# A change to a kernel

A Trainium2 kernel in raw Bass. Each change is traced through the code before it is run; then its result is given, and at the end why.

## The inputs

The reference program's inputs, by name, type and shape:

~~~text
x: float32 [3125, 256]
src: int32 [50000]
dst: int32 [50000]
edge_attr_16: float32 [50000, 16]
L0_gnn_mW1: float32 [528, 512]
L0_gnn_mb1: float32 [512]
L0_gnn_mW2: float32 [512, 256]
L0_gnn_mb2: float32 [256]
L0_gnn_uW1: float32 [512, 512]
L0_gnn_ub1: float32 [512]
L0_gnn_uW2: float32 [512, 256]
L0_gnn_ub2: float32 [256]
L1_gnn_W1: float32 [256, 256]
L1_gnn_b1: float32 [256]
L1_gnn_W2: float32 [256, 256]
L1_gnn_b2: float32 [256]
L1_gnn_W3: float32 [256, 256]
L1_gnn_b3: float32 [256]
~~~

## The kernel

This version passes the check below. Parts that the changes do not touch are left out, as marked.

~~~python
from contextlib import ExitStack
import concourse.bass as bass
from concourse import mybir
P = 128
ALU = mybir.AluOpType
ACT = mybir.ActivationFunctionType
AX = mybir.AxisListType
F32 = mybir.dt.float32
BF16 = mybir.dt.bfloat16
I32 = mybir.dt.int32
N = 3125
E = 50000
D = 256
HID = 512
EF = 16
NW = -(-N // P)
NPAD = NW * P
TAIL = N - (NW - 1) * P
EPS = 1e-5
CH = 7
COLS = 392
# ... lines 22 to 24 left out
BINS = NW + 1
NT = -(-E // P) + NW
LT = NT + 2
HALVES = COLS // (2 * CH)
# ... lines 29 to 34 left out
def blocks(eng, count, unroll, lo, hi, body):
    for i in range(lo):
        for j in range(unroll):
            body(i, j)
    with eng.Fori(lo, hi) as i:
        for j in range(unroll):
            body(i, j)
    for i in range(hi, -(-count // unroll)):
        for j in range(unroll):
            if i * unroll + j < count:
                body(i, j)
def inside(i, j, unroll, n):
    return not isinstance(i, int) or 0 <= i * unroll + j < n
def windows(nc, eng, tile_map, i, lag, unroll):
    first, skip, n = i * unroll - lag, 0, unroll
# ... lines 50 to 64 left out
    def sb(self, name, shape, dt=F32):
        return self.stack.enter_context(self.nc.sbuf_tensor(name, shape, dt))
    def ps(self, name, shape, dt=F32):
        return self.stack.enter_context(self.nc.psum_tensor(name, shape, dt))
    def sem(self, name):
        return self.stack.enter_context(self.nc.semaphore(name))
class Chain:
    def __init__(self, eng, sem):
        self.eng, self.sem, self.n = eng, sem, 0
    def __call__(self, ins):
        self.n += 1
        ins.then_inc(self.sem, 1)
        self.eng.wait_ge(self.sem, self.n)
def sort_and_embed(nc, io, dr, keep):
    with ExitStack() as stack:
        g = Names(nc, stack)
        key = [g.sb(f"key{n}", [P, COLS], I32) for n in range(2)]
        key_hi = g.sb("key_hi", [P, COLS], I32)
        key_lo_w = g.sb("key_lo", [P, LT], I32)
        key_lo = key_lo_w[:, 0:COLS]
# ... lines 85 to 91 stand in the diff
        posi, pos_lo = key_hi, key_lo
        row_src = g.sb("row_src", [P, COLS], I32)
        tot = g.sb("tot", [P, BINS])
# ... lines 95 to 106 stand in the diff
            "p (s t w) -> p s t w", s=2, t=CH)
        ring_i = ring[:, :, :, :].rearrange("p s t w -> p (s t w)").bitcast(I32).rearrange(
# ... lines 109 to 111 left out
        FR = 11
# ... lines 113 to 118 left out
        before_m = g.sb("before_m", [P, P])
        ones = g.sb("ones", [P, P])
        onehot_lo = g.sb("onehot_lo", [P, 4, CH, P], BF16)
        stats = g.sb("stats", [P, NW, 6])
        mv = g.sb("mv", [P, NW, 2])
        std = g.sb("std", [P, NW])
        rstd = g.sb("rstd", [P, NW])
        nmr = g.sb("nmr", [P, NW])
# ... lines 127 to 129 left out
        b1 = g.sb("b1", [P, HID])
        vA = g.sb("vA", [P, HID])
        rA = g.sb("rA", [P, HID])
        bst = g.sb("bst", [P, 2, HID])
        we, we_r = vA[0:EF, :], rA[0:EF, :]
        we_part = [bst[0:EF, :, :].rearrange("p s n -> p (s n)").bitcast(BF16)[:, n * HID:(n + 1) * HID]
                   for n in range(3)]
        pA = [g.ps(f"pA{n}", [P, HID]) for n in range(2)]
# ... lines 138 to 144 stand in the diff
        feat_whole = g.sem("feat_whole")
        feat_in = [g.sem(f"feat_in{n}") for n in range(2)]
        w_in = g.sem("w_in")
# ... lines 148 to 151 left out
        filled = g.sem("filled")
        own = g.sem("dve_own")
# ... lines 154 to 159 stand in the diff
        payload = g.sem("payload")
        scattered = [g.sem(f"scattered{n}") for n in range(2)]
# ... lines 162 to 166 left out
        ht_ready = g.sem("ht_ready")
# ... lines 168 to 170 left out
        a_hi = g.sem("a_hi")
        ra_ready = g.sem("ra_ready")
        a_mid = g.sem("a_mid")
        a_lo = g.sem("a_lo")
        b_ready = g.sem("b_ready")
        b_out = [g.sem(f"b_out{n}") for n in range(2)]
        deg_ready = g.sem("deg_ready")
# ... lines 178 to 185 stand in the diff
            sp.wait_ge(keys_set, 2)
            for n, a in enumerate((io["src"], io["dst"])):
                sp.dma_start(key[n][0:FULLP, :], a[0:FULLP * COLS].rearrange("(p t) -> p t", t=COLS)
                             ).then_inc(keys_in, 16)
                sp.dma_start(key[n][FULLP:FULLP + 1, 0:LASTC],
                             a[FULLP * COLS:E].rearrange("(p t) -> p t", p=1)).then_inc(keys_in, 16)
            sp.wait_ge(x_zero, 1)
            sp.dma_start(keep.resid[:, 0:NW - 1, :], io["x"][0:(NW - 1) * P, :].rearrange("(w p) d -> p w d", p=P)
                         ).then_inc(x_in, 16)
# ... lines 195 to 200 left out
            for n in range(LT // FR):
                sp.dma_start(dr.src_list[:, n * FR:(n + 1) * FR, :], fill[:, :, :]).then_inc(filled, 16)
            sp.dma_start(dr.dst_list[:, :, :], fill_d[:, :, :]).then_inc(filled, 16)
            feat_rows = dr.feat.rearrange("(p t) f -> p (t f)", t=COLS)
            def load_feat(i, j):
                s = 2 * i + j
                if not isinstance(i, int) or s >= 2:
                    sp.wait_ge(payload, 14 * (s - 1))
                sp.dma_start(feat[:, j, :, :].rearrange("p t f -> p (t f)"),
                             feat_rows[:, bass.ds(s * 2 * CH * EF, 2 * CH * EF)]).then_inc(feat_in[j], 16)
            def step(i, j):
                load_feat(i, j)
                if inside(i, j - 1, 2, NW):
                    sp.wait_ge(ht_ready, 2 * i + j)
                    sp.dma_start(dr.hT[bass.ds(2 * i + j - 1, 1), :, :].rearrange("w p n -> p (w n)"),
                                 hT[:, (j - 1) % 2, :]).then_inc(ht_out[(j - 1) % 2], 16)
                if inside(i, j - 2, 2, NW):
                    sp.wait_ge(b_ready, 2 * i + j - 1)
# ... lines 219 to 228 stand in the diff
            sp.wait_ge(ht_out[0], 16 * (NW - NW // 2))
            sp.wait_ge(b_out[0], 16 * (NW - NW // 2))
            sp.wait_ge(b_out[1], 16 * (NW // 2))
        @block.gpsimd
        def _(pool):
            turn = g.sem("turn_sort")
            for n in range(2):
                nc.gpsimd.memset(key[n][:, :], PADKEY).then_inc(keys_set, 1)
            nc.gpsimd.memset(keep.resid[:, NW - 1, :], 0.0).then_inc(x_zero, 1)
            nc.gpsimd.iota(iota_i[:, :], [[1, P]], base=0, channel_multiplier=0).then_inc(iota_ready, 1)
            nc.gpsimd.iota(part_i[:, :], [[0, 1]], base=0, channel_multiplier=1).then_inc(iota_ready, 1)
            nc.gpsimd.iota(tile_no[:, :], [[1, NT]], base=0, channel_multiplier=0).then_inc(iota_ready, 1)
# ... lines 241 to 259 left out
        def _(act):
# ... lines 261 to 268 left out
            def step(i, j):
# ... lines 270 to 277 left out
                if inside(i, j - 1, 2, NW):
                    b = (j - 1) % 2
                    act.wait_ge(trh_done, s)
                    if not isinstance(i, int) or s >= 3:
                        act.wait_ge(ab_done, s - 2)
                        act.wait_ge(ht_out[b], 16 * (i + (j - 1) // 2))
# ... lines 284 to 290 stand in the diff
                    if isinstance(i, int) and s == 2:
# ... lines 292 to 298 stand in the diff
        @block.vector
        def _(dve):
            v = nc.vector
            link = Chain(dve, own)
# ... lines 303 to 306 left out
            v.tensor_scalar(keep.ident[:, :], keep.iota[:, :], part[:, 0:1], None, ALU.is_equal).then_inc(consts, 1)
            v.tensor_scalar(keep.ident16[:, :], keep.iota[:, :], part[:, 0:1], None, ALU.is_equal).then_inc(consts, 1)
            v.tensor_scalar(before_m[:, :], keep.iota[:, :], part[:, 0:1], None, ALU.is_gt).then_inc(consts, 1)
# ... lines 310 to 385 stand in the diff
                    if not isinstance(i, int) or s > 0:
# ... lines 387 to 393 left out
                    v.tensor_copy(hi3, e.unsqueeze(2).to_broadcast([P, CH, 3, EF])).then_inc(payload, 1)
                    v.tensor_copy(ring[:, c, :, 0], lo16[0][:, bass.ds(t0, CH)]).then_inc(payload, 1)
                    v.tensor_copy(ring_i[:, c, :, 1], key[1][:, bass.ds(t0, CH)]).then_inc(payload, 1)
                    v.tensor_copy(ring_row[:, c, :], row_src[:, bass.ds(t0, CH)]).then_inc(payload, 1)
                    dve.wait_ge(payload, done + 4)
                    v.tensor_tensor(rest[:, c, :, :], e, f16[:, :, 4:4 + EF], ALU.subtract).then_inc(payload, 1)
                    dve.wait_ge(payload, done + 5)
                    v.tensor_copy(mid2, rest[:, c, :, :].unsqueeze(2).to_broadcast([P, CH, 2, EF])
                                  ).then_inc(payload, 1)
# ... lines 403 to 408 stand in the diff
                        if not isinstance(i, int) or s > 0:
                            dve.wait_ge(hist_done, 4 * s + k - 3)
                        lo = lo16[n][:, bass.ds((2 * s + c) * CH, CH)]
# ... lines 412 to 414 left out
                if inside(i, j - 1, 2, NW):
                    dve.wait_ge(h_ready, s)
                    r = keep.resid[:, bass.ds(s - 1, 1), :].rearrange("p w d -> p (w d)")
                    v.tensor_tensor(r, r, h[:, (j - 1) % 2, :], ALU.add).then_inc(resid_done, 1)
                if inside(i, j - 2, 2, NW):
                    dve.wait_ge(ab_done, s - 1)
                    v.tensor_tensor(vA[:, :], pA[j][:, :], b1[:, :], ALU.add).then_inc(va_ready, 1)
# ... lines 422 to 433 stand in the diff
            dve.wait_ge(sq_ready, 1)
            link(v.reciprocal(keep.dis[:, :], keep.dis[:, :]))
        @block.tensor
# ... lines 437 to 453 stand in the diff
                    last.then_inc(trh_done, 1)
                if inside(i, j - 1, 2, NW):
                    b = (j - 1) % 2
                    pe.wait_ge(ht_ready, s)
# ... lines 458 to 460 left out
                    if isinstance(i, int) and s == 1:
                        pe.wait_ge(w_in, 48)
                    for out, k0 in ((pA[b], 0), (pB[b], 2)):
                        for k in range(2):
                            last = mm(out[:, :], hT[:, b, k * P:(k + 1) * P], w1[:, k0 + k, :],
                                      start=(k == 0), stop=(k == 1))
                    last.then_inc(ab_done, 1)
                for c in range(2):
                    for n in range(2):
                        pe.wait_ge(oh_ready, 4 * s + 2 * c + n + 1)
                        for t in range(CH):
                            first = isinstance(i, int) and s == 0 and c == 0 and t == 0
                            end = isinstance(i, int) and s == HALVES - 1 and c == 1 and t == CH - 1
                            rhs = onehot_hi[n][:, 0:NW, bass.ds((2 * s + c) * CH + t, 1)].rearrange("p b t -> p (b t)")
                            last = mm(pH[n][:, 0:NW], onehot_lo[:, 2 * c + n, t, :], rhs, start=first, stop=end,
# ... lines 476 to 481 stand in the diff
        self.row = g.sb(f"d_row_{name}", [P, 2, LC], I32)
        self.copied = g.sem(f"d_copied_{name}")
        self.out = [g.sem(f"d_out_{name}_{n}") for n in range(2)]
def scatter_pairs(nc, pool, dr, keep, ring, turn, i, k, col0):
# ... lines 486 to 497 left out
        bass.IndirectOffsetOnAxis(ap=ring.row[:, c, k % LC:k % LC + 1], axis=0),
        ring.pair[:, c, k % LC, :], None).then_inc(ring.out[c], 16)
def edge_mlp(nc, io, dr, keep):
    with ExitStack() as stack:
# ... lines 502 to 506 left out
        BR = 8
# ... lines 508 to 514 left out
        turned = g.sb("turned", [P, 2, 2 * P], BF16)
# ... lines 516 to 518 left out
        pT = [g.ps(f"pTurn{n}", [P, 2 * HID], BF16) for n in range(2)]
        pE = [g.ps(f"pEdge{n}", [P, HID]) for n in range(2)]
# ... lines 521 to 523 left out
        b_in = [g.sem(f"b_in{n}") for n in range(BR)]
# ... lines 525 to 535 left out
        def _(sp):
            def step(i, j):
                if j % LC:
                    return
                b = j // LC
                if not isinstance(i, int) or i > 0:
                    sp.wait_ge(pre_ready, T * i + j + LC - T)
                sp.dma_start(rows[:, b, :, :], dr.src_list[:, bass.ds(T * i + j, LC), :]).then_inc(rows_in[b], 16)
            blocks(sp, NT, T, 1, LAST, step)
        @block.gpsimd
        def _(pool):
            turn = g.sem("turn_edge")
            def step(i, j):
                if j % LC == 0:
                    pool.wait_ge(rows_in[j // LC], 16 * (i + 1))
                if not isinstance(i, int) or i > 0 or j >= BR:
                    pool.wait_ge(pre_ready, T * i + j - BR + 1)
                hold(pool, turn)
                nc.gpsimd.indirect_dma_start(
                    brow[:, j % BR, :], None, dr.B,
                    bass.IndirectOffsetOnAxis(ap=rows_i[:, j // LC, j % LC, 1:2], axis=0)).then_inc(b_in[j % BR], 16)
# ... lines 557 to 569 left out
        def _(pe):
            mm = nc.tensor.matmul
            win = {}
            def step(i, j):
# ... lines 574 to 584 left out
                if inside(i, j - 1, T, NT):
                    b = (j - 1) % 2
                    pe.wait_ge(turn_copied, t)
                    if not isinstance(i, int) or t >= 3:
                        pe.wait_ge(pre_ready, t - 2)
# ... lines 590 to 596 stand in the diff
                    pe.wait_ge(hid_ready, t - 1)
                    if not isinstance(i, int) or t >= 4:
                        pe.wait_ge(s_added, t - 3)
                    mm(pN[j % 2][:, :], oh32[:, (j - 2) % 4, :], hid[:, j % 2, :], start=True, stop=True
# ... lines 601 to 604 left out
            def step(i, j):
                t = T * i + j
                if inside(i, j, T, NT):
                    act.wait_ge(turn_done, t + 1)
                    if not isinstance(i, int) or t >= 2:
                        act.wait_ge(edge_done, t - 1)
                    nc.scalar.copy(turned[:, j % 2, 0:P], pT[j % 2][:, 0:P])
                    nc.scalar.copy(turned[0:EW, j % 2, P:2 * P], pT[j % 2][0:EW, P:2 * P]).then_inc(turn_copied, 1)
                if inside(i, j - 1, T, NT):
                    b = (j - 1) % 2
                    act.wait_ge(pre_ready, t)
                    if not isinstance(i, int) or t >= 3:
                        act.wait_ge(node_done, t - 2)
                    nc.scalar.activation(hid[:, b, :], pre[:, b, :], ACT.Relu).then_inc(hid_ready, 1)
# ... lines 619 to 652 left out
def node_mlp(nc, io, dr, keep):
    with ExitStack() as stack:
# ... lines 655 to 657 left out
        uw2 = g.sb("uw2", [P, 4, D])
        mb2 = g.sb("mb2", [P, D])
        ub2 = g.sb("ub2", [P, D])
        ub1 = g.sb("ub1", [P, 4])
        hT = g.sb("hT3", [P, 2, D])
        pairs = PairRing(g, "node")
        turn = g.sem("turn_node")
        s_win = g.sb("s_win", [P, 2, HID])
        sT = g.sb("sT", [P, 2, HID])
        agg = g.sb("agg", [P, 2, D])
        aggT = g.sb("aggT", [P, 2, D])
        uT = g.sb("uT", [P, 2, HID])
        xm = g.sb("xm", [P, D])
        stats = g.sb("stats3", [P, NW, 6])
        mv = g.sb("mv3", [P, NW, 2])
        std = g.sb("std3", [P, NW])
        pS = [g.ps(f"pS3_{n}", [P, HID]) for n in range(2)]
# ... lines 675 to 678 left out
        w_in = g.sem("w_in3")
# ... lines 680 to 693 left out
        own = g.sem("own3")
        var_ready = g.sem("var_ready3")
        std_ready = g.sem("std_ready3")
        def walk(eng, body):
            blocks(eng, NW + 4, 2, 3, NW // 2, body)
# ... lines 699 to 709 left out
            def step(i, j):
                if inside(i, j, 2, NW):
                    s = 2 * i + j
                    if not isinstance(i, int) or s >= 2:
                        sp.wait_ge(u_done, s - 1)
                    sp.dma_start(hT[:, j, :], dr.hT[bass.ds(s, 1), :, :].rearrange("w p n -> p (w n)")
                                 ).then_inc(h_in[j], 16)
            walk(sp, step)
        @block.gpsimd
        def _(pool):
            first = 8 * (NT // 16 - 1)
# ... lines 721 to 729 left out
        def _(pe):
            mm = nc.tensor.matmul
            pe.wait_ge(w_in, 16 * 9)
            def step(i, j):
# ... lines 734 to 770 left out
                if inside(i, j, 2, NW):
# ... lines 772 to 774 left out
                    for k in range(4):
                        last = nc.tensor.transpose(pS[j][:, k * P:(k + 1) * P],
# ... lines 777 to 780 left out
        def _(act):
            def step(i, j):
                s = 2 * i + j
                looped = not isinstance(i, int)
                if inside(i, j - 3, 2, NW):
# ... lines 786 to 789 left out
                    for m in range(4):
                        nc.scalar.activation(uT[:, b, m * P:(m + 1) * P], pU[b][:, m * P:(m + 1) * P], ACT.Relu,
                                             bias=ub1[:, m:m + 1]).then_inc(u_ready, 1)
# ... lines 793 to 807 left out
        def _(dve):
# ... lines 809 to 839 left out
            v.tensor_scalar(std[:, :], mv[:, :, 1], EPS, None, ALU.add).then_inc(var_ready, 1)
            dve.wait_ge(std_ready, 1)
            link(v.reciprocal(keep.rstd[:, :], std[:, :]))
            link(v.scalar_tensor_tensor(out=keep.nmr[:, :], in0=mv[:, :, 0], scalar=-1.0, in1=keep.rstd[:, :],
                                        op0=ALU.mult, op1=ALU.mult))
def project(nc, io, dr, keep, layer):
    with ExitStack() as stack:
        g = Names(nc, stack)
# ... lines 848 to 853 stand in the diff
        pY = [g.ps(f"pY_{layer}_{n}", [P, HID]) for n in range(2)]
        w_in = g.sem(f"w_in_{layer}")
        z_ready = g.sem(f"z_ready_{layer}")
        h_ready = g.sem(f"h_ready_{layer}")
        tr_done = g.sem(f"tr_done_{layer}")
        ht_ready = g.sem(f"ht_ready_{layer}")
        y_done = g.sem(f"y_done_{layer}")
        y_ready = g.sem(f"y_ready_{layer}")
        y_out = g.sem(f"y_out_{layer}")
        pairs_in = g.sem(f"pairs_in_{layer}")
        def walk(eng, body):
            blocks(eng, NW + 3, 2, 2, NW // 2, body)
        block = stack.enter_context(nc.Block())
        @block.sync
        def _(sp):
# ... lines 869 to 874 stand in the diff
                s = 2 * i + j
                if inside(i, j - 3, 2, NW):
                    sp.wait_ge(y_ready, s - 2)
                    sp.dma_start(dr.Y[bass.ds((s - 3) * P, P), :], keep.acc[:, bass.ds((s - 3) * D, D)]
                                 ).then_inc(y_out, 16)
            walk(sp, step)
            sp.wait_ge(y_out, 16 * NW)
            if layer == 1:
                sp.wait_ge(pairs_in, 16)
# ... lines 884 to 890 stand in the diff
                if layer > 1 and inside(i, j, 2, NW):
                    if looped or s >= 2:
                        dve.wait_ge(h_ready, s - 1)
# ... lines 894 to 899 stand in the diff
                                    keep.dis[:, bass.ds(s - 3, 1)], None, ALU.mult).then_inc(y_ready, 1)
            walk(dve, step)
        @block.scalar
        def _(act):
            def step(i, j):
                s = 2 * i + j
                looped = not isinstance(i, int)
                if inside(i, j, 2, NW):
                    if looped or s >= 2:
                        act.wait_ge(tr_done, s - 1)
                    if layer == 1:
                        nc.scalar.activation(h[:, j, :], keep.resid[:, bass.ds(s, 1), :].rearrange("p w d -> p (w d)"),
                                             ACT.Relu, bias=keep.nmr[:, bass.ds(s, 1)],
                                             scale=keep.rstd[:, bass.ds(s, 1)]).then_inc(h_ready, 1)
                    else:
                        act.wait_ge(z_ready, s + 1)
                        nc.scalar.activation(h[:, j, :], z[:, j, :], ACT.Gelu_apprx_tanh).then_inc(h_ready, 1)
                if inside(i, j - 1, 2, NW):
                    b = (j - 1) % 2
                    act.wait_ge(tr_done, s)
                    if looped or s >= 3:
                        act.wait_ge(y_done, s - 2)
                    nc.scalar.copy(hT[:, b, :], pT[b][:, 0:D]).then_inc(ht_ready, 1)
# ... lines 923 to 929 stand in the diff
                if inside(i, j, 2, NW):
                    pe.wait_ge(h_ready, s + 1)
                    if looped or s >= 2:
                        pe.wait_ge(ht_ready, s - 1)
                    for k in range(2):
                        last = nc.tensor.transpose(pT[j][:, k * P:(k + 1) * P], h[:, j, k * P:(k + 1) * P],
                                                   keep.ident[:, :])
                    last.then_inc(tr_done, 1)
                if inside(i, j - 1, 2, NW):
                    b = (j - 1) % 2
                    pe.wait_ge(ht_ready, s)
                    if looped or s >= 3:
                        pe.wait_ge(y_ready, s - 2)
                    for k in range(2):
                        last = nc.tensor.matmul(pY[b][:, 0:D], hT[:, b, k * P:(k + 1) * P], w[:, k, :],
                                                start=(k == 0), stop=(k == 1))
                    last.then_inc(y_done, 1)
            walk(pe, step)
def spread(nc, io, dr, keep, layer):
    with ExitStack() as stack:
        g = Names(nc, stack)
        R = GATHERS
# ... lines 952 to 955 left out
        index_ready = g.sem(f"index_ready_{layer}")
        oh_ready = g.sem(f"oh_ready_{layer}")
        rows_in = keep.rows_in
        before = 16 * (NT // R) * (layer - 1)
        node_done = g.sem(f"node_done_{layer}")
        added = g.sem(f"added_{layer}")
        pairs_i = keep.pairs_i
        LAST = NT // R - 1
        block = stack.enter_context(nc.Block())
        @block.gpsimd
        def _(pool):
            turn = g.sem(f"turn_{layer}")
            def step(i, j):
                t = R * i + j
                if j % 2 == 0:
                    pool.wait_ge(index_ready, (R // 2) * i + j // 2 + 1)
                if not isinstance(i, int) or t >= R:
                    pool.wait_ge(node_done, t - R + 1)
                hold(pool, turn)
                nc.gpsimd.indirect_dma_start(
                    rows[:, j, :], None, dr.Y,
                    bass.IndirectOffsetOnAxis(ap=index[:, j // 2, j % 2:j % 2 + 1], axis=0)).then_inc(rows_in[j], 16)
# ... lines 978 to 980 left out
            def step(i, j):
                t = R * i + j
                pe.wait_ge(oh_ready, t + 1)
                pe.wait_ge(rows_in[j], 16 * i + (16 + before))
                if not isinstance(i, int) or t >= 4:
                    pe.wait_ge(added, t - 3)
                nc.tensor.matmul(pN[j % 4][:, 0:D], onehot[:, j, :], rows[:, j, :], start=True, stop=True
                                 ).then_inc(node_done, 1)
            blocks(pe, NT, R, 1, LAST, step)
        @block.vector
        def _(dve):
            v = nc.vector
            win = {}
            def step(i, j):
                t = R * i + j
                if j == 0:
                    win.clear()
                    win.update(windows(nc, dve, keep.dst_map, i, R, R))
                if inside(i, j - R, R, NT):
                    dve.wait_ge(node_done, t - R + 1)
                    if not isinstance(i, int) or t > R:
                        dve.wait_ge(added, t - R)
                    sw = keep.acc[:, bass.ds(win[j] * D, D)]
                    v.tensor_tensor(sw, sw, pN[j % 4][:, 0:D], ALU.add).then_inc(added, 1)
                if inside(i, j, R, NT):
                    v.tensor_scalar(onehot[:, j, :], keep.iota[:, :], keep.pairs[:, bass.ds(t, 1), 1:2].rearrange(
                        "p t w -> p (t w)"), None, ALU.is_equal).then_inc(oh_ready, 1)
                    if j % 2:
                        v.tensor_copy(index[:, j // 2, :], pairs_i[:, bass.ds(t - 1, 2), 0]).then_inc(index_ready, 1)
            blocks(dve, NT + R, R, 2, NT // R, step)
# ... lines 1011 to 1025 stand in the diff
                sp.dma_start(out[w * P:w * P + n, :], keep.resid[0:n, w, :]).then_inc(stored, 16)
            sp.wait_ge(stored, 16 * NW)
# ... lines 1028 to 1040 stand in the diff
    dr, keep = Store(), Store()
    with ExitStack() as stack:
        g = Names(nc, stack)
        dr.src_list = nc.dram_tensor("src_list", [P, LT, ROW], F32).ap()
        dr.dst_list = nc.dram_tensor("dst_list", [P, LT, 2], F32).ap()
        dr.feat = nc.dram_tensor("feat_rows", [COLS * P, EF], F32).ap()
        dr.hT = nc.dram_tensor("hT_rows", [NW, P, D], F32).ap()
        dr.B = nc.dram_tensor("B_rows", [NPAD, HID], F32).ap()
        dr.Y = nc.dram_tensor("Y_rows", [NPAD, D], F32).ap()
        keep.resid = g.sb("resid", [P, NW, D])
        keep.iota = g.sb("iota", [P, P])
        keep.iota16 = g.sb("iota16", [P, P], BF16)
        keep.ident = g.sb("ident", [P, P])
        keep.ident16 = g.sb("ident16", [P, P], BF16)
        keep.dis = g.sb("dis", [P, NW])
        keep.deg_src = g.sb("deg_src", [P, NW])
        keep.rstd = g.sb("rstd_k", [P, NW])
        keep.nmr = g.sb("nmr_k", [P, NW])
        keep.src_map = g.sb("src_map", [1, NT], I32)
# ... lines 1060 to 1066 stand in the diff
            keep.pair_flat = pair
            keep.pair = keep.pair_w[:, 0:COLS, :]
            keep.pair_i = pair[:, :].bitcast(I32).rearrange("p (t w) -> p t w", w=2)[:, 0:COLS, :]
# ... lines 1070 to 1075 left out
        keep.acc = g.sb("acc", [P, NW * D])
        pairs = g.sb("pairs", [P, LT * 2])
        keep.pairs = pairs[:, :].rearrange("p (t w) -> p t w", w=2)
        keep.pairs_i = pairs[:, :].bitcast(I32).rearrange("p (t w) -> p t w", w=2)
        keep.rows_in = [g.sem(f"y_rows_in_{n}") for n in range(GATHERS)]
        for layer in (1, 2, 3):
# ... lines 1082 to 1087 left out
def kernel(**inputs):
# ... lines 1089 to 1093 left out
    arrays, io = {}, {}
    for name in _INS:
        a = _np.ascontiguousarray(inputs[name])
        arrays[f"in_{name}_dram"] = a
        io[name] = nc.dram_tensor(f"in_{name}_dram", a.shape, _mybir.dt.from_np(a.dtype), kind="ExternalInput").ap()
# ... lines 1099 to 1102 left out
~~~

## The check

Each version is built for the chip and then run in the instruction-level simulator with its race detector on. The run must end, and the outputs must be finite and agree with the reference within bounds. A version can fail by a data race, a semaphore race, a deadlock, NaN or inf, wrong values, a read of memory that it has not written, or a refusal by the build. The simulator fills memory that was never written with NaN and refuses most reads of bytes that still belong to an earlier tile.

## Change 1, to the kernel above

~~~diff
--- before.py
+++ after.py
@@ -85,7 +85,7 @@
         hi16 = g.sb("hi16", [P, COLS], BF16)
         lo16 = [g.sb(f"lo16_{n}", [P, COLS], BF16) for n in range(2)]
         onehot_hi = [g.sb(f"onehot_hi{n}", [P, BINS, COLS], BF16) for n in range(2)]
-        count = keep.A[:, :, :].rearrange("p s n -> p (s n)")[:, 0:2 * BINS * COLS].bitcast(F32)
+        count = keep.A[:, 3 * NW * HID - 2 * BINS * COLS:3 * NW * HID].bitcast(F32)
         count3 = count.rearrange("p (b t) -> p b t", b=BINS)
         posf_w = g.sb("posf", [P, LT])
         posf = posf_w[:, 0:COLS]
@@ -95,12 +95,14 @@
         before = g.sb("before", [P, BINS])
         tiles_i = g.sb("tiles_i", [P, NW], I32)
         tiles_f = g.sb("tiles_f", [P, NW])
-        tiles_end = g.sb("tiles_end", [P, NW])
+        tiles_end = [g.sb(f"tiles_end{n}", [P, NW]) for n in range(2)]
+        end_diag = g.sb("end_diag", [NW, NW])
+        end_col = g.sb("end_col", [NW, 1])
         start = g.sb("start", [P, BINS])
         offset = g.sb("offset", [P, BINS])
-        tile_no = key_lo_w[0:1, 0:NT]
-        tile_nof = g.sb("tile_nof", [1, NT])
-        tile_win = posf_w[0:1, 0:NT]
+        tile_no = key_lo_w[:, 0:NT]
+        tile_nof = g.sb("tile_nof", [P, NT])
+        ended = posf_w[0:NW - 1, 0:NT]
         feat = g.sb("feat", [P, 2, 2 * CH, EF])
         ring = g.sb("ring", [P, 2, CH, ROW])
         ring16 = ring[:, :, :, :].rearrange("p s t w -> p (s t w)").bitcast(BF16).rearrange(
@@ -138,7 +140,8 @@
         pB = [g.ps(f"pB{n}", [P, HID]) for n in range(2)]
         pT = [g.ps(f"pT{n}", [P, HID]) for n in range(2)]
         pH = [g.ps(f"pH{n}", [P, HID]) for n in range(2)]
-        pS = [pT[0], pT[1]]
+        sum_before, sum_all = pT[1][:, 0:BINS], pT[1][:, 32:32 + BINS]
+        PLACE = 3
         keys_set = g.sem("keys_set")
         keys_in = g.sem("keys_in")
         x_in = g.sem("x_in")
@@ -154,6 +157,9 @@
         consts = g.sem("consts")
         tot_ready = g.sem("tot_ready")
         sums_done = g.sem("sums_done")
+        sums_used = g.sem("sums_used")
+        end_ready = g.sem("end_ready")
+        map_done = g.sem("map_done")
         var_ready = g.sem("var_ready")
         std_ready = g.sem("std_ready")
         ln_ready = g.sem("ln_ready")
@@ -178,8 +184,10 @@
         sq_ready = g.sem("sq_ready")
         we_parts = g.sem("we_parts")
         we_out = g.sem("we_out")
+        def a_part(w, k):
+            return keep.A[:, bass.ds(w * (3 * HID) + k * HID, HID)]
         def walk(eng, body):
-            blocks(eng, HALVES, 2, 2, NW // 2, body)
+            blocks(eng, HALVES, 2, 3, NW // 2, body)
         block = stack.enter_context(nc.Block())
         @block.sync
         def _(sp):
@@ -219,10 +227,10 @@
                     sp.dma_start(dr.B[bass.ds((2 * i + j - 2) * P, P), :], bst[:, j % 2, :]
                                  ).then_inc(b_out[j % 2], 16)
             sp.wait_ge(feat_whole, 48)
+            walk(sp, step)
             sp.wait_ge(we_parts, 1)
             for s, which in enumerate((0, 1, 2, 0, 1, 0)):
                 sp.dma_start(keep.we[s * EF:(s + 1) * EF, :], we_part[which][:, :]).then_inc(we_out, 16)
-            walk(sp, step)
             sp.wait_ge(we_out, 16 * SPLITS)
             for q in ht_out:
                 sp.wait_ge(q, 16 * (NW // 2))
@@ -284,7 +292,7 @@
                     nc.scalar.copy(hT[:, b, :], pT[b][:, 0:D]).then_inc(ht_ready, 1)
                 if inside(i, j - 2, 2, NW):
                     act.wait_ge(va_ready, s - 1)
-                    nc.scalar.copy(keep.A[:, 0, bass.ds((s - 2) * HID, HID)], vA[:, :]).then_inc(a_hi, 1)
+                    nc.scalar.copy(a_part(s - 2, 0), vA[:, :]).then_inc(a_hi, 1)
                     act.wait_ge(ab_done, s - 1)
                     if not isinstance(i, int) or s >= 4:
                         act.wait_ge(b_out[j], 16 * (i - 1))
@@ -292,7 +300,7 @@
                         act.wait_ge(we_out, 16 * SPLITS)
                     nc.scalar.copy(bst[:, j, :], pB[j][:, :]).then_inc(b_ready, 1)
                     act.wait_ge(ra_ready, s - 1)
-                    nc.scalar.copy(keep.A[:, 1, bass.ds((s - 2) * HID, HID)], rA[:, :]).then_inc(a_mid, 1)
+                    nc.scalar.copy(a_part(s - 2, 1), rA[:, :]).then_inc(a_mid, 1)
             walk(act, step)
             act.wait_ge(deg_ready, 2)
             nc.scalar.activation(keep.dis[:, :], keep.dis[:, :], ACT.Sqrt).then_inc(sq_ready, 1)
@@ -310,76 +318,82 @@
             v.memset(ones[:, :], 1.0).then_inc(consts, 1)
             v.tensor_copy(tile_nof[:, :], tile_no[:, :]).then_inc(consts, 1)
             dve.wait_ge(consts, 6)
-            def positions(n, row, tile_map):
+            def many(count, op):
+                for b in range(count):
+                    op(b).then_inc(own, 1)
+                link.n += count
+                dve.wait_ge(own, link.n)
+            def find_bins(n):
                 link(v.tensor_scalar(key_hi[:, :], key[n][:, :], 7, None, ALU.arith_shift_right))
                 link(v.tensor_scalar(key_lo[:, :], key[n][:, :], P - 1, None, ALU.bitwise_and))
                 link(v.tensor_copy(hi16[:, :], key_hi[:, :]))
                 link(v.tensor_copy(lo16[n][:, :], key_lo[:, :]))
-                for b in range(BINS):
-                    last = v.tensor_scalar(onehot_hi[n][:, b, :], hi16[:, :], float(b), None, ALU.is_equal)
-                    if b < BINS - 1:
-                        last.then_inc(own, 1)
-                        link.n += 1
-                link(last)
-                flat = onehot_hi[n][:, :, :].rearrange("p b t -> p (b t)")
-                link(v.tensor_tensor_scan(count, flat, flat, 0.0, ALU.add, ALU.max))
-                ends = count3[:, :, COLS - 1]
-                link(v.tensor_copy(tot[:, :], ends))
-                link(v.tensor_tensor(tot[:, 1:BINS], tot[:, 1:BINS], count3[:, 0:BINS - 1, COLS - 1], ALU.subtract))
-                v.tensor_copy(tot[:, 0:1], tot[:, 0:1]).then_inc(tot_ready, 1)
+                many(BINS, lambda b: v.tensor_scalar(onehot_hi[n][:, b, :], hi16[:, :], float(b), None, ALU.is_equal))
+            def count_bins(n, b0, b1):
+                flat = onehot_hi[n][:, b0:b1, :].rearrange("p b t -> p (b t)")
+                first = count[:, b0 * COLS - 1:b0 * COLS] if b0 else 0.0
+                link(v.tensor_tensor_scan(count[:, b0 * COLS:b1 * COLS], flat, flat, first, ALU.add, ALU.max))
+            def total_bins(n):
+                link(v.tensor_copy(tot[:, :], count3[:, :, COLS - 1]))
+                v.tensor_tensor(tot[:, 1:BINS], tot[:, 1:BINS], count3[:, 0:BINS - 1, COLS - 1], ALU.subtract
+                                ).then_inc(tot_ready, 1)
+            def start_bins(n):
                 dve.wait_ge(sums_done, n + 1)
-                link(v.tensor_scalar(tiles_i[:, :], pS[1][:, 0:NW], float(P - 1), None, ALU.add))
+                link(v.tensor_scalar(tiles_i[:, :], sum_all[:, 0:NW], float(P - 1), None, ALU.add))
+                v.tensor_copy(before[:, :], sum_before).then_inc(sums_used, 1)
                 link(v.tensor_scalar(tiles_i[:, :], tiles_i[:, :], 7, None, ALU.arith_shift_right))
                 link(v.tensor_copy(tiles_f[:, :], tiles_i[:, :]))
-                link(v.tensor_tensor_scan(tiles_end[:, :], tiles_f[:, :], tiles_f[:, :], 0.0, ALU.add, ALU.max))
+                link(v.tensor_tensor_scan(tiles_end[n][:, :], tiles_f[:, :], tiles_f[:, :], 0.0, ALU.add, ALU.max))
                 link(v.memset(start[:, NW:BINS], float(NT)))
-                link(v.tensor_tensor(start[:, 0:NW], tiles_end[:, :], tiles_f[:, :], ALU.subtract))
+                link(v.tensor_tensor(start[:, 0:NW], tiles_end[n][:, :], tiles_f[:, :], ALU.subtract))
                 link(v.scalar_tensor_tensor(out=offset[:, :], in0=start[:, :], scalar=float(P),
-                                            in1=pS[0][:, 0:BINS], op0=ALU.mult, op1=ALU.add))
+                                            in1=before[:, :], op0=ALU.mult, op1=ALU.add))
                 link(v.tensor_scalar(offset[:, :], offset[:, :], -1.0, None, ALU.add))
                 link(v.tensor_tensor(offset[:, 1:BINS], offset[:, 1:BINS], count3[:, 0:BINS - 1, COLS - 1],
                                      ALU.subtract))
-                for b in range(BINS):
-                    last = v.scalar_tensor_tensor(out=count3[:, b, :], in0=count3[:, b, :], scalar=offset[:, b:b + 1],
-                                                  in1=onehot_hi[n][:, b, :], op0=ALU.add, op1=ALU.mult)
-                    if b < BINS - 1:
-                        last.then_inc(own, 1)
-                        link.n += 1
-                link(last)
-                link(v.tensor_reduce(posf[:, :], count3.rearrange("p b t -> p t b"), AX.X, ALU.add))
+            def place_in_bins(n):
+                many(BINS, lambda b: v.scalar_tensor_tensor(
+                    out=count3[:, b, :], in0=count3[:, b, :], scalar=offset[:, b:b + 1],
+                    in1=onehot_hi[n][:, b, :], op0=ALU.add, op1=ALU.mult))
+            def rows_of_list(row):
                 link(v.tensor_copy(posi[:, :], posf[:, :]))
                 link(v.tensor_scalar(pos_lo[:, :], posi[:, :], P - 1, None, ALU.bitwise_and))
                 link(v.tensor_scalar(posi[:, :], posi[:, :], 7, None, ALU.arith_shift_right))
                 link(v.scalar_tensor_tensor(out=row[:, :], in0=pos_lo[:, :], scalar=float(LT), in1=posi[:, :],
                                             op0=ALU.mult, op1=ALU.add))
-                link(v.memset(tile_win[:, :], 0.0))
-                for b in range(NW - 1):
-                    link(v.scalar_tensor_tensor(out=tile_win[:, :], in0=tile_nof[:, :], scalar=tiles_end[0:1, b:b + 1],
-                                                in1=tile_win[:, :], op0=ALU.is_ge, op1=ALU.add))
-                link(v.tensor_copy(tile_map[:, :], tile_win[:, :]))
+            def positions():
+                link(v.tensor_reduce(posf[:, :], count3.rearrange("p b t -> p t b"), AX.X, ALU.add))
+            def find_windows(n, tile_map):
+                link(v.tensor_tensor(end_diag[:, :], tiles_end[n][0:NW, :], keep.ident[0:NW, 0:NW], ALU.mult))
+                link(v.tensor_reduce(end_col[:, :], end_diag[:, :], AX.X, ALU.add))
+                v.tensor_scalar(ended, tile_nof[0:NW - 1, :], end_col[0:NW - 1, 0:1], None, ALU.is_ge
+                                ).then_inc(end_ready, 1)
+                dve.wait_ge(map_done, n + 1)
+                link(v.tensor_copy(tile_map[:, :], pT[n][0:1, 0:NT]))
             dve.wait_ge(keys_in, 64)
-            positions(0, row_src, keep.src_map)
-            dve.wait_ge(x_in, 32)
-            for w in range(NW):
-                link(v.bn_stats(stats[:, w, :], keep.resid[:, w, :]))
-            for w in range(NW):
-                link(v.bn_aggr(mv[:, w, :], stats[:, w, :]))
-            v.tensor_scalar(std[:, :], mv[:, :, 1], EPS, None, ALU.add).then_inc(var_ready, 1)
-            dve.wait_ge(std_ready, 1)
-            v.reciprocal(rstd[:, :], std[:, :]).then_inc(ln_ready, 1)
-            dve.wait_ge(ln_ready, 1)
-            v.scalar_tensor_tensor(out=nmr[:, :], in0=mv[:, :, 0], scalar=-1.0, in1=rstd[:, :],
-                                   op0=ALU.mult, op1=ALU.mult).then_inc(ln_ready, 1)
-            dve.wait_ge(w_in, 48)
-            link(v.tensor_copy(we_part[0][:, :], we[:, :]))
-            link(v.tensor_tensor(we_r[:, :], we[:, :], we_part[0][:, :], ALU.subtract))
-            link(v.tensor_copy(we_part[1][:, :], we_r[:, :]))
-            v.tensor_tensor(we_part[2][:, :], we_r[:, :], we_part[1][:, :], ALU.subtract).then_inc(we_parts, 1)
-            positions(1, keep.row_dst, keep.dst_map)
-            dve.wait_ge(filled, 16 * (LT // FR + 1))
-            link(v.tensor_copy(keep.pair_i[:, :, 0], key[0][:, :]))
-            link(v.tensor_copy(keep.pair[:, :, 1], lo16[1][:, :]))
-            def step(i, j):
+            find_bins(0)
+            count_bins(0, 0, BINS)
+            total_bins(0)
+            start_bins(0)
+            place_in_bins(0)
+            positions()
+            rows_of_list(row_src)
+            def layer_norm():
+                dve.wait_ge(x_in, 32)
+                many(NW, lambda w: v.bn_stats(stats[:, w, :], keep.resid[:, w, :]))
+                many(NW, lambda w: v.bn_aggr(mv[:, w, :], stats[:, w, :]))
+                v.tensor_scalar(std[:, :], mv[:, :, 1], EPS, None, ALU.add).then_inc(var_ready, 1)
+                dve.wait_ge(std_ready, 1)
+                v.reciprocal(rstd[:, :], std[:, :]).then_inc(ln_ready, 1)
+                dve.wait_ge(ln_ready, 1)
+                v.scalar_tensor_tensor(out=nmr[:, :], in0=mv[:, :, 0], scalar=-1.0, in1=rstd[:, :],
+                                       op0=ALU.mult, op1=ALU.mult).then_inc(ln_ready, 1)
+                dve.wait_ge(w_in, 48)
+                link(v.tensor_copy(we_part[0][:, :], we[:, :]))
+                link(v.tensor_tensor(we_r[:, :], we[:, :], we_part[0][:, :], ALU.subtract))
+                link(v.tensor_copy(we_part[1][:, :], we_r[:, :]))
+                v.tensor_tensor(we_part[2][:, :], we_r[:, :], we_part[1][:, :], ALU.subtract).then_inc(we_parts, 1)
+            def pack_rows(i, j):
                 s = 2 * i + j
                 dve.wait_ge(feat_in[j], 16 * (i + 1))
                 for c in range(2):
@@ -403,6 +417,31 @@
                     dve.wait_ge(payload, done + 6)
                     v.tensor_tensor(f16[:, :, 4 + 5 * EF:4 + 6 * EF], rest[:, c, :, :],
                                     f16[:, :, 4 + 3 * EF:4 + 4 * EF], ALU.subtract).then_inc(payload, 1)
+            def destination_list(s):
+                if s == 0:
+                    find_bins(1)
+                elif s == 1:
+                    count_bins(1, 0, BINS // 2)
+                elif s == 2:
+                    count_bins(1, BINS // 2, BINS)
+                    total_bins(1)
+                elif s == PLACE:
+                    start_bins(1)
+                    place_in_bins(1)
+                elif s == PLACE + 1:
+                    positions()
+                elif s == PLACE + 2:
+                    rows_of_list(keep.row_dst)
+                    dve.wait_ge(filled, 16 * (LT // FR + 1))
+                    link(v.tensor_copy(keep.pair_i[:, :, 0], key[0][:, :]))
+                    link(v.tensor_copy(keep.pair[:, :, 1], lo16[1][:, :]))
+            def step(i, j):
+                s = 2 * i + j
+                pack_rows(i, j)
+                if isinstance(i, int) and s == 0:
+                    layer_norm()
+                if isinstance(i, int):
+                    destination_list(s)
                 for c in range(2):
                     for n in range(2):
                         k = 2 * c + n
@@ -422,12 +461,14 @@
                     dve.wait_ge(a_hi, s - 1)
                     if not isinstance(i, int) or s > 2:
                         dve.wait_ge(a_mid, s - 2)
-                    v.tensor_tensor(rA[:, :], vA[:, :], keep.A[:, 0, bass.ds((s - 2) * HID, HID)], ALU.subtract
+                    v.tensor_tensor(rA[:, :], vA[:, :], a_part(s - 2, 0), ALU.subtract
                                     ).then_inc(ra_ready, 1)
                     dve.wait_ge(a_mid, s - 1)
-                    v.tensor_tensor(keep.A[:, 2, bass.ds((s - 2) * HID, HID)], rA[:, :],
-                                    keep.A[:, 1, bass.ds((s - 2) * HID, HID)], ALU.subtract).then_inc(a_lo, 1)
+                    v.tensor_tensor(a_part(s - 2, 2), rA[:, :],
+                                    a_part(s - 2, 1), ALU.subtract).then_inc(a_lo, 1)
             walk(dve, step)
+            find_windows(0, keep.src_map)
+            find_windows(1, keep.dst_map)
             dve.wait_ge(hist_done, 4 * HALVES)
             v.tensor_copy(keep.deg_src[:, :], pH[0][:, 0:NW]).then_inc(deg_ready, 1)
             v.tensor_scalar(keep.dis[:, :], pH[1][:, 0:NW], 1.0, None, ALU.add).then_inc(deg_ready, 1)
@@ -437,17 +478,20 @@
         def _(pe):
             mm = nc.tensor.matmul
             pe.wait_ge(consts, 6)
-            for n in range(2):
+            def sums(n):
                 pe.wait_ge(tot_ready, n + 1)
-                mm(pS[0][:, 0:BINS], before_m[:, :], tot[:, :], start=True, stop=True)
-                mm(pS[1][:, 0:BINS], ones[:, :], tot[:, :], start=True, stop=True).then_inc(sums_done, 1)
-            pe.wait_ge(payload, 1)
+                mm(sum_before, before_m[:, :], tot[:, :], start=True, stop=True)
+                mm(sum_all, ones[:, :], tot[:, :], start=True, stop=True).then_inc(sums_done, 1)
+                pe.wait_ge(sums_used, n + 1)
+            sums(0)
             def step(i, j):
                 s = 2 * i + j
                 if inside(i, j, 2, NW):
                     pe.wait_ge(h_ready, s + 1)
                     if not isinstance(i, int) or s >= 2:
                         pe.wait_ge(ht_ready, s - 1)
+                    if isinstance(i, int) and s == PLACE:
+                        sums(1)
                     for k in range(2):
                         last = nc.tensor.transpose(pT[j][:, k * P:(k + 1) * P], h[:, j, k * P:(k + 1) * P],
                                                    keep.ident[:, :])
@@ -476,6 +520,11 @@
                                       skip_group_check=True)
                         last.then_inc(hist_done, 1)
             walk(pe, step)
+            for n in range(2):
+                pe.wait_ge(end_ready, n + 1)
+                if n == 0:
+                    pe.wait_ge(ht_ready, NW)
+                mm(pT[n][:, 0:NT], ones[0:NW - 1, :], ended, start=True, stop=True).then_inc(map_done, 1)
 class PairRing:
     def __init__(self, g, name):
         self.pair = g.sb(f"d_pair_{name}", [P, 2, LC, 2])
@@ -590,7 +639,7 @@
                     w = win[j]
                     mm(pE[b][:, :], turned[0:EW, b, P:2 * P], keep.we[:, :], start=True, stop=False)
                     for k in range(3):
-                        last = mm(pE[b][:, :], turned[:, b, 0:P], keep.A[:, k, bass.ds(w * HID, HID)],
+                        last = mm(pE[b][:, :], turned[:, b, 0:P], keep.A[:, bass.ds(w * (3 * HID) + k * HID, HID)],
                                   start=False, stop=(k == 2))
                     last.then_inc(edge_done, 1)
                 if inside(i, j - 2, T, NT):
@@ -848,6 +897,8 @@
         w = g.sb(f"w_{layer}", [P, 2, D])
         bias = g.sb(f"bias_{layer}", [P, D])
         z = g.sb(f"z_{layer}", [P, 2, D])
+        b3 = g.sb(f"b3_{layer}", [P, D])
+        b3_added = g.sem(f"b3_added_{layer}")
         h = g.sb(f"h_{layer}", [P, 2, D])
         hT = g.sb(f"hT_{layer}", [P, 2, D])
         pT = [g.ps(f"pT_{layer}_{n}", [P, HID]) for n in range(2)]
@@ -869,6 +920,7 @@
             sp.dma_start(w[:, :, :], io[f"L1_gnn_W{layer}"].rearrange("(k p) n -> p k n", p=P)).then_inc(w_in, 16)
             if layer > 1:
                 sp.dma_start(bias[:, :], io[f"L1_gnn_b{layer - 1}"].partition_broadcast(P)).then_inc(w_in, 16)
+                sp.dma_start(b3[:, :], io["L1_gnn_b3"].partition_broadcast(P)).then_inc(w_in, 16)
             else:
                 sp.dma_start(keep.pairs[:, :, :], dr.dst_list[:, :, :]).then_inc(pairs_in, 16)
             def step(i, j):
@@ -884,7 +936,7 @@
         @block.vector
         def _(dve):
             v = nc.vector
-            dve.wait_ge(w_in, 16 * (1 + (layer > 1)))
+            dve.wait_ge(w_in, 16 * (1 + 2 * (layer > 1)))
             def step(i, j):
                 s = 2 * i + j
                 looped = not isinstance(i, int)
@@ -894,6 +946,9 @@
                     v.scalar_tensor_tensor(out=z[:, j, :], in0=keep.acc[:, bass.ds(s * D, D)],
                                            scalar=keep.dis[:, bass.ds(s, 1)], in1=bias[:, :],
                                            op0=ALU.mult, op1=ALU.add).then_inc(z_ready, 1)
+                if layer == 2 and inside(i, j, 2, NW):
+                    x = keep.resid[:, bass.ds(s, 1), :].rearrange("p w d -> p (w d)")
+                    v.tensor_tensor(x, x, b3[:, :], ALU.add).then_inc(b3_added, 1)
                 if inside(i, j - 3, 2, NW):
                     dve.wait_ge(y_done, s - 2)
                     v.tensor_scalar(keep.acc[:, bass.ds((s - 3) * D, D)], pY[(j - 3) % 2][:, 0:D],
@@ -923,7 +978,7 @@
             walk(act, step)
         @block.tensor
         def _(pe):
-            pe.wait_ge(w_in, 16 * (1 + (layer > 1)))
+            pe.wait_ge(w_in, 16 * (1 + 2 * (layer > 1)))
             def step(i, j):
                 s = 2 * i + j
                 looped = not isinstance(i, int)
@@ -1011,15 +1066,11 @@
 def finish(nc, io, dr, keep, out):
     with ExitStack() as stack:
         g = Names(nc, stack)
-        bias = g.sb("bias_out", [P, D])
-        b_in = g.sem("b_in_out")
-        own = g.sem("own_out")
         res = g.sem("res_out")
         stored = g.sem("stored")
         block = stack.enter_context(nc.Block())
         @block.sync
         def _(sp):
-            sp.dma_start(bias[:, :], io["L1_gnn_b3"].partition_broadcast(P)).then_inc(b_in, 16)
             for w in range(NW):
                 sp.wait_ge(res, w + 1)
                 n = P if w < NW - 1 else TAIL
@@ -1028,13 +1079,10 @@
         @block.vector
         def _(dve):
             v = nc.vector
-            dve.wait_ge(b_in, 16)
             for w in range(NW):
-                a = keep.acc[:, w * D:(w + 1) * D]
-                v.scalar_tensor_tensor(out=a, in0=a, scalar=keep.dis[:, w:w + 1], in1=bias[:, :],
-                                       op0=ALU.mult, op1=ALU.add).then_inc(own, 1)
-                dve.wait_ge(own, w + 1)
-                v.tensor_tensor(keep.resid[:, w, :], keep.resid[:, w, :], a, ALU.add).then_inc(res, 1)
+                r = keep.resid[:, w, :]
+                v.scalar_tensor_tensor(out=r, in0=keep.acc[:, w * D:(w + 1) * D], scalar=keep.dis[:, w:w + 1], in1=r,
+                                       op0=ALU.mult, op1=ALU.add).then_inc(res, 1)
 class Store:
     pass
 def build(nc, io, out):
@@ -1060,7 +1108,7 @@
         keep.dst_map = g.sb("dst_map", [1, NT], I32)
         with ExitStack() as inner:
             k = Names(nc, inner)
-            keep.A = k.sb("A", [P, 3, NW * HID], BF16)
+            keep.A = k.sb("A", [P, NW * 3 * HID], BF16)
             keep.row_dst = k.sb("row_dst", [P, COLS], I32)
             pair = k.sb("pair", [P, LT * 2])
             keep.pair_w = pair[:, :].rearrange("p (t w) -> p t w", w=2)
~~~

### Trace

1. Hunks in order.
 - `count` moves to the tail of `keep.A`, now `[P, NW*3*HID]`.
 - `tiles_end` is doubled; `end_diag`, `end_col` and a full-height `tile_nof` are new; `ended` aliases `posf_w`.
 - The sums leave `pS` for `pT[1]` columns 0:26 and 32:58. `PLACE = 3`.
 - New semaphores are `sums_used`, `end_ready`, `map_done`.
 - `a_part` is added, and `walk` peels 3 trips instead of 2.
 - In the sync block, `walk(sp, step)` moves ahead of `sp.wait_ge(we_parts, 1)` and the six `we_out` DMAs.
 - Scalar engine: A writes go through `a_part`.
 - Vector: `positions` is split; layer norm and the `we_part` split move into step 0, and the destination list into steps 0 to 5; window maps come after the walk.
 - Tensor: `sums(0)` comes first, `sums(1)` inside step 3, and the map matmuls after the walk. `pe.wait_ge(payload, 1)` goes.
 - `edge_mlp` indexes the new A layout. `project` gains `b3`, added to `keep.resid` in layer 2. `finish` is fused.

2. Does `count` collide with A while both live? A has 25*3*512 = 38400 bf16 per partition. `count` takes 2*26*392 = 20384 of them, from element 18016 (byte 36032, a multiple of 4). Window w starts at 1536*w; window 11 covers 16896 to 18432 and is the first to overlap. It is written at step 13, behind `va_ready` 12, which Vector raises after its step 4, where `positions()` last reads `count3`. Windows 0 to 2 end at 4608. Closed by `act.wait_ge(va_ready, s - 1)`.

3. Does the trip count fit? HALVES = 392/14 = 28 and NW//2 = 12. Integer trips i = 0..2 give s = 0..5, which reach `PLACE + 2` = 5. The loop runs i = 3..11 (s = 6..23), and the tail i = 12, 13 (s = 24..27) matches no branch of `destination_list`. In the loop every `inside` index is from 4 to 23, inside 25 windows. Consistent.

4. Are the sums in `pT[1]` safe? Before the walk nothing else has used the bank. `sums(0)` raises `sums_done` to 1; Vector reads `sum_all`, then `sum_before`, and the second read raises `sums_used`, for which the tensor engine waits. The second matmul with `start=True` clears bits, not data, as the PSUM page of the Trainium skill states, so `sum_before` survives. At s = 3 the tensor engine has already waited for `ht_ready` 2, so the transposes of windows 0 and 1 are copied out before `sums(1)` writes. This bank use holds.

5. `before` is written with `.then_inc(sums_used, 1)` and read later by the `offset` instruction. Vector itself waits only on `own` in between. Five linked instructions on the same FIFO engine, each waited for, lie between writer and reader. The VectorE page says a single intervening Vector operation removes the stale read it measured. It is a slight doubt about the race detector, not a demonstrated fault.

6. Why did the sync block move? `we_parts` now comes from `layer_norm()`, called in Vector step 0 after `pack_rows(i, j)`, which begins `dve.wait_ge(feat_in[j], 16 * (i + 1))`. Those features are loaded by `load_feat` inside sync's walk. Had sync waited for `we_parts` before its walk, step 0 could not start, so the walk goes first. Who then waits for `we_out`, and when?

7. The scalar engine does. Its step has `if isinstance(i, int) and s == 2:` followed directly by `act.wait_ge(we_out, 16 * SPLITS)`, then `nc.scalar.copy(bst[:, j, :], pB[j][:, :]).then_inc(b_ready, 1)`. The reason is real: `we_part` is a view of `bst`, so its DMAs must have read it before `bst` is overwritten. Trip i = 1, j = 0 is an integer trip, so this wait is issued. All printed `we_out` increments are in sync's six-DMA loop, now after `walk(sp, step)`.

8. Follow sync by hand.
 - s = 0: `load_feat(0, 0)` only.
 - s = 1: `load_feat`, then window 0 of hT, waiting `ht_ready` 1.
 - s = 2: `load_feat` waits `payload` 14, met by Vector's step 0 (two halves of 7). Then `ht_ready` 2 for hT window 1. Then `inside(1, -2, 2, 25)` is 0 <= 0 < 25, so `sp.wait_ge(b_ready, 2 * i + j - 1)` waits for `b_ready` 1.

 The first `b_ready` increment is the scalar copy that sits behind `we_out` 16*SPLITS. Sync reaches those DMAs only when its walk is over. So sync waits for scalar and scalar for sync.

9. Do the engines really get that far?
 - Vector step 0: `feat_in[0]` 16 arrives, `layer_norm` sees `x_in`, `std_ready` and `w_in`, raising `we_parts` to 1.
 - Vector step 1: `feat_in[1]` 16 arrives; histogram waits are for 1 to 4, from tensor step 0.
 - Tensor step 1: transposes, then window 0's projections, `ab_done` 1.
 - Vector step 2: `count_bins`, `total_bins`, histogram waits 5 to 8 from tensor step 1, `h_ready` 2, `ab_done` 1, then `va_ready` 1.
 - Scalar step 2: `trh_done` 2, `va_ready` 1, `a_hi` 1, `ab_done` 1, then `we_out` with value 0: stuck.

 Vector then sticks on `a_mid` 1, because that copy follows in scalar's stream. The tensor engine cannot pass `h_ready` 4 at s = 3. Gpsimd's omitted lines feed scatters; the code shows no sign that they raise `we_out`, and sync's own tail waits for exactly its six-DMA total.

10. Remaining places.
 - Map matmuls: `ended` is 24 rows by NT = 391 + 25 = 416 columns, and the output is 416 fp32, under the 512 of one bank. `dve.wait_ge(map_done, n + 1)` stands before `ended` is rewritten for n = 1.
 - `tile_nof` is filled from `tile_no` before `find_bins(0)` overwrites `key_lo`, with all rows written by iota.
 - Layers 2 and 3 load `b3` under the raised count 16*3, which both Vector and tensor await. Layer 2 alone adds it, once per window.
 - `finish` reads `keep.acc` and `keep.resid` in a later block and writes `resid` in place elementwise. None of these stops the run earlier.

11. Weighing. The cycle in steps 7 to 9 is on every schedule: each engine's stream is in order, and the only visible producer of `we_out` lies behind a wait that needs its own effect. The doubt in step 5 is slight. The forecast is that the run stops in the sort-and-embed block at step 2, with sync on `b_ready`, scalar on `we_out` and Vector on `a_mid`: a deadlock.

Verdict before the run: it deadlocks (chance of passing: 2 in 100).

### Result

The version deadlocked.

~~~text
DeadlockException: Deadlock detected!
simulate(): machine quiescent with 8 timeline(s) still parked — deadlock:
  Core 0: ACT waits for SP, SP waits for ACT.
  The program has branches, so an instruction said to be still to come may never run.
  Core 0: ACT is stuck at I-328 (TensorCopy, kernel.py:301): we_out (Sem145) is 0 and must be >= 96. SP I-218 (DMACopy, kernel.py:233) would add 16, but comes 37 instructions after I-113, where SP is stuck; 5 more instructions would add to it.
  Core 0: SP is stuck at I-113 (DMACopy, kernel.py:227): b_ready (Sem139) is 0 and must be >= 1. ACT I-328 (TensorCopy, kernel.py:301) would add 1, but ACT is stuck at it; 8 more instructions would add to it.
  Core 0: PE is stuck at I-1558 (EventSemaphore, just before kernel.py:483): h_ready (Sem127) is 3 and must be >= 4. ACT I-333 (Activation, kernel.py:283) would add 1, but comes 3 instructions after I-328, where ACT is stuck; 5 more instructions would add to it.
  Core 0: DVE is stuck at I-819 (TensorTensor, kernel.py:467): a_mid (Sem137) is 0 and must be >= 1. ACT I-330 (TensorCopy, kernel.py:303) would add 1, but comes 1 instruction after I-328, where ACT is stuck; 8 more instructions would add to it.
  Core 0: PL is stuck at I-255 (EventSemaphore, just before kernel.py:261): payload (Sem122) is 42 and must be >= 49. DVE I-822 (TensorCopy, kernel.py:408) would add 1, but comes 2 instructions after I-819, where DVE is stuck; 125 more instructions would add to it.
~~~

## Trying a fix

Steps 7 and 8 found it: ACT needs `we_out` (Sem145) at 96, SP needs `b_ready` (Sem139) at 1, and the six DMAs (kernel.py:233) follow `walk(sp, step)`. A repair can issue them inside the walk, after `load_feat(0, 0)`, which Vector needs to raise `we_parts`, and before the `b_ready` wait at step 2.

~~~diff
--- before.py
+++ after.py
@@ -219,4 +219,8 @@
             def step(i, j):
                 load_feat(i, j)
+                if isinstance(i, int) and 2 * i + j == 1:
+                    sp.wait_ge(we_parts, 1)
+                    for s, which in enumerate((0, 1, 2, 0, 1, 0)):
+                        sp.dma_start(keep.we[s * EF:(s + 1) * EF, :], we_part[which][:, :]).then_inc(we_out, 16)
                 if inside(i, j - 1, 2, NW):
                     sp.wait_ge(ht_ready, 2 * i + j)
@@ -229,7 +233,4 @@
             sp.wait_ge(feat_whole, 48)
             walk(sp, step)
-            sp.wait_ge(we_parts, 1)
-            for s, which in enumerate((0, 1, 2, 0, 1, 0)):
-                sp.dma_start(keep.we[s * EF:(s + 1) * EF, :], we_part[which][:, :]).then_inc(we_out, 16)
             sp.wait_ge(we_out, 16 * SPLITS)
             for q in ht_out:
~~~

At step 1 both feature loads are already issued, and Vector raises `we_parts` in step 0 without needing anything later from sync. The six DMAs then bring `we_out` to 96 before sync waits for `b_ready`, so scalar may overwrite `bst`. The count stays six. What remains is what the deadlock hid: the second run of the `before` read of step 5 (in `start_bins(1)`), the shared `pT[1]` bank at `sums(1)` and the omitted Gpsimd lines. These are modest risks. Chance of passing: 86 in 100.

The patched version stopped with an error in the simulator.

~~~text
RuntimeError: Attempt to wait on semaphore #146 res_out but uncleared and last updated by turn_sort
~~~

### A second try, on top of the first

The first fault is gone; the run now reaches the wait for `res_out`, which sits in `finish`, and shows another fault that the deadlock hid. `res_out` was given number 146, still holding `turn_sort` counts. `we_out` was 145 and `turn_sort` is created after it, so 146 is its number. It is also the first freed, because its stack closes newest first. So `res_out`, the first semaphore of `finish`, is likely the first reused after the fresh numbers ran out. Change 1 adds six before `finish`: `sums_used`, `end_ready`, `map_done`, and `b3_added` in each of three projections; before it, `finish` still found four fresh numbers. A repair that gives `finish` fresh numbers must free two, for `res_out` and `stored`. Nothing waits for `b3_added`, and layers 1 and 3 never raise it; dropping it frees three and removes no ordering.

~~~diff
--- before.py
+++ after.py
@@ -900,5 +900,4 @@
         z = g.sb(f"z_{layer}", [P, 2, D])
         b3 = g.sb(f"b3_{layer}", [P, D])
-        b3_added = g.sem(f"b3_added_{layer}")
         h = g.sb(f"h_{layer}", [P, 2, D])
         hT = g.sb(f"hT_{layer}", [P, 2, D])
@@ -950,5 +949,5 @@
                 if layer == 2 and inside(i, j, 2, NW):
                     x = keep.resid[:, bass.ds(s, 1), :].rearrange("p w d -> p (w d)")
-                    v.tensor_tensor(x, x, b3[:, :], ALU.add).then_inc(b3_added, 1)
+                    v.tensor_tensor(x, x, b3[:, :], ALU.add)
                 if inside(i, j - 3, 2, NW):
                     dve.wait_ge(y_done, s - 2)
~~~

Three numbers come free and `finish` needs two, so both `res_out` and `stored` should be fresh, with one to spare. This rests on `res_out` being the first reused number. The add keeps its place in Vector's stream, and later instructions there raise `y_ready` before the block ends. The new risk is an add without a semaphore meeting the race detector when `finish` reads `keep.resid`; other unsignalled instructions in the kernel pass, so the risk is small. Chance of passing: 85 in 100.

The patched version passed the check.

The patched version passed: the cycle is gone and `res_out` no longer meets a used number. It was not run on a chip. Both patches cure rather than quiet the check, and no wait is loosened. The allocator is not printed, so the order of reuse and the four fresh numbers for `finish` before the change are guesses; the pass fits them without proving them. Sync's step 1 now holds window 0's hT store behind `we_parts`. `z_ready` and `pairs_in` are still created in layers that do not use them.

## Why change 1 failed

The deciding rule, from the code and the message: a wait holds everything behind it in its engine's stream. The cycle holds on every schedule, so a chip would hang too (not run); the Trainium skill's page on debugging hangs lists unsatisfiable semaphore waits as a cause. In the passing kernel the six DMAs stood before the walk, and Vector raised `we_parts` before its own walk.

The second fault has its own rule, from the second message: a semaphore number that is reused without being cleared still holds its old count, and a wait for at least some count could pass early on it. What likely protected `finish` before the change was a supply of numbers not yet used.

The trace in hindsight. The forecast was right. Steps 7 and 8 decided it, and step 9 named the places where scalar, Vector and PE stop. Steps 7 and 9 rested on left-out lines: the value of `SPLITS` and the Pool body were not printed. The message settles both: 96 = 16*6, with SP I-218 and five more instructions as the only adders. `payload` 42 = 3*14 agrees with two halves of 7 per step. Step 5's doubt about `before` is answered for the simulator, since the patched version passed with those lines unchanged; that settles nothing about the chip. Step 1's list of new semaphores is incomplete: it names three and leaves out `b3_added`, which each of the three projections creates and no later step mentions. The trace also did not count semaphore numbers, and the deadlock hid the reuse until the first patch let the run reach `finish`.

To carry over. When a block of DMAs moves to the other side of a loop on its issuing queue, find every wait on its semaphore and check that no earlier trip of that loop needs what such a waiter produces; here the loop's first step also had to precede the block, so only a place inside the loop satisfied both. Count new semaphores as well, above all those that nothing waits for.
